# Completion wait for the output stores at the end of a four-layer GNN kernel (GCN, GIN, edge attention, SAGE)

A Trainium2 kernel in raw Bass, reviewed for correctness before it was run.

## The reference

~~~python
import numpy as np
import jax
import jax.numpy as jnp
def _softmax(x, axis=-1):
    return jax.nn.softmax(x, axis=axis)
def _gelu(x):
    return jax.nn.gelu(x, approximate=True)
def _silu(x):
    return jax.nn.silu(x)
def _sigmoid(x):
    return jax.nn.sigmoid(x)
def _layernorm(x, axis=-1, eps=1e-05):
    m = jnp.mean(x, axis=axis, keepdims=True)
    v = jnp.var(x, axis=axis, keepdims=True)
    return (x - m) / jnp.sqrt(v + eps)
def _scatter_add(tgt, idx, src, axis=0):
    return tgt.at[idx].add(src)
def _segment_sum(src, seg, n):
    return jax.ops.segment_sum(src, seg, n)
kernel_name = 'mk_gnn_preln_d4_gnn_r8_617a9c'
def setup_inputs(seed: int=0):
    np.random.seed(seed)
    _w = jnp.asarray
    def _rec_inputs():
        import jax
        import jax.numpy as jnp
        _gk = jax.random.key(seed)
        x = -0.000202 + 1 * jax.random.normal(jax.random.fold_in(_gk, 1), (6250, 128), jnp.float32)
        src = jax.random.randint(jax.random.fold_in(_gk, 2), (100000,), 0, 6250, jnp.int32)
        dst = jnp.minimum((6250 * jax.random.uniform(jax.random.fold_in(_gk, 3), (100000,)) ** 2.0).astype(jnp.int32), 49999)
        _o = jnp.argsort(dst, stable=True)
        src = src[_o]
        dst = dst[_o]
        edge_attr_128 = -8.513e-05 + 0.999844 * jax.random.normal(jax.random.fold_in(_gk, 12), (100000, 128), jnp.float32)
        edge_weight = jax.random.uniform(jax.random.fold_in(_gk, 14), (100000,), jnp.float32, 0.0, 1)
        edge_weight1 = jax.random.uniform(jax.random.fold_in(_gk, 15), (100000, 1), jnp.float32, 0.0, 0.999998)
        return (x, src, dst, edge_attr_128, edge_weight, edge_weight1)
    x, src, dst, edge_attr_128, edge_weight, edge_weight1 = _rec_inputs()
    def _L0_gnn_setup():
        import jax, jax.numpy as jnp
        import numpy as np
        N = 6250
        E = 100000
        D_IN = 128
        D_HID = 128
        NUM_LAYERS = 3
        def _gcn_layer(h, src, dst, norm, W, b, n):
            h = h @ W
            msg = h[src] * norm[:, None]
            out = jax.ops.segment_sum(msg, dst, num_segments=n)
            return out + b
        key = jax.random.key(seed)
        ks = jax.random.split(key, 8)
        x = jax.random.normal(ks[0], (N, D_IN), dtype=jnp.float32)
        edge_index = jax.random.randint(ks[1], (2, E), 0, N, dtype=jnp.int64)
        edge_weight = jnp.ones((E,), dtype=jnp.float32)
        def w(k, fi, fo):
            return jax.random.normal(k, (fi, fo), dtype=jnp.float32) * (1.0 / np.sqrt(fi))
        W0 = w(ks[2], D_IN, D_HID)
        b0 = jnp.zeros((D_HID,), dtype=jnp.float32)
        W1 = w(ks[3], D_HID, D_HID)
        b1 = jnp.zeros((D_HID,), dtype=jnp.float32)
        W2 = w(ks[4], D_HID, D_HID)
        b2 = jnp.zeros((D_HID,), dtype=jnp.float32)
        return {'x': x, 'edge_index': edge_index, 'edge_weight': edge_weight, 'W0': W0, 'b0': b0, 'W1': W1, 'b1': b1, 'W2': W2, 'b2': b2}
    _L0_gnn_all = _L0_gnn_setup()
    _L0_gnn_in = {k: v for k, v in _L0_gnn_all.items() if k in ('W0', 'b0', 'W1', 'b1', 'W2', 'b2')}
    del _L0_gnn_all
    def _L1_gnn_setup():
        import jax, jax.numpy as jnp
        import numpy as np
        EPS = 0.0
        key = jax.random.key(seed)
        kx, ke, kw, k1, k2 = jax.random.split(key, 5)
        N, E, D, H = (12500, 75000, 128, 128)
        x = jax.random.normal(kx, (N, D), dtype=jnp.float32)
        edge_index = jax.random.randint(ke, (2, E), 0, N, dtype=jnp.int64)
        edge_weight = jax.random.uniform(kw, (E,), dtype=jnp.float32)
        W1 = jax.random.normal(k1, (D, H), dtype=jnp.float32) * (1.0 / np.sqrt(D))
        b1 = jnp.zeros((H,), dtype=jnp.float32)
        W2 = jax.random.normal(k2, (H, D), dtype=jnp.float32) * (1.0 / np.sqrt(H))
        b2 = jnp.zeros((D,), dtype=jnp.float32)
        return {'x': x, 'edge_index': edge_index, 'edge_weight': edge_weight, 'W1': W1, 'b1': b1, 'W2': W2, 'b2': b2}
    _L1_gnn_all = _L1_gnn_setup()
    _L1_gnn_in = {k: v for k, v in _L1_gnn_all.items() if k in ('W1', 'b1', 'W2', 'b2')}
    del _L1_gnn_all
    def _L2_gnn_setup():
        import jax, jax.numpy as jnp
        import numpy as np
        import math
        NUM_HEADS = 8
        HEAD_DIM = 16
        SCALE = 1.0 / math.sqrt(HEAD_DIM)
        def _segment_softmax(logits, seg, num):
            m = jax.ops.segment_max(logits, seg, num_segments=num)
            m = jax.lax.stop_gradient(jnp.where(jnp.isfinite(m), m, 0.0))
            e = jnp.exp(logits - m[seg])
            den = jax.ops.segment_sum(e, seg, num_segments=num)
            den = jnp.where(den == 0, 1.0, den)
            return e / den[seg]
        key = jax.random.key(seed)
        ks = jax.random.split(key, 9)
        N, E, F = (6250, 80000, 128)
        node_h = jax.random.normal(ks[0], (N, F), jnp.float32)
        edge_h = jax.random.normal(ks[1], (E, F), jnp.float32)
        distance = jax.random.uniform(ks[2], (E, 1), jnp.float32, minval=0.1, maxval=1.0)
        src = jax.random.randint(ks[3], (E,), 0, N, jnp.int32)
        dst = jax.random.randint(ks[4], (E,), 0, N, jnp.int32)
        def lin(k):
            kw, kb = jax.random.split(k)
            W = jax.random.normal(kw, (F, F), jnp.float32) / math.sqrt(F)
            b = jax.random.normal(kb, (F,), jnp.float32) * 0.02
            return (W, b)
        Wq, bq = lin(ks[5])
        Wk, bk = lin(ks[6])
        Wv, bv = lin(ks[7])
        Wo, bo = lin(ks[8])
        lam = jnp.array(1.0, jnp.float32)
        return dict(node_h=node_h, edge_h=edge_h, distance=distance, Wq=Wq, bq=bq, Wk=Wk, bk=bk, Wv=Wv, bv=bv, Wo=Wo, bo=bo, lam=lam, src=src, dst=dst)
    _L2_gnn_all = _L2_gnn_setup()
    _L2_gnn_in = {k: v for k, v in _L2_gnn_all.items() if k in ('Wq', 'bq', 'Wk', 'bk', 'Wv', 'bv', 'Wo', 'bo', 'lam')}
    del _L2_gnn_all
    def _L3_gnn_setup():
        import jax, jax.numpy as jnp
        import numpy as np
        EPS = 1e-12
        key = jax.random.key(seed)
        k1, k2, k3, k4, k5 = jax.random.split(key, 5)
        N, E, D = (12500, 200000, 128)
        x = jax.random.normal(k1, (N, D), dtype=jnp.float32)
        edge_index = jax.random.randint(k2, (2, E), 0, N, dtype=jnp.int64)
        W_l = jax.random.normal(k3, (D, D), dtype=jnp.float32) * 0.05
        b_l = jax.random.normal(k4, (D,), dtype=jnp.float32) * 0.05
        W_r = jax.random.normal(k5, (D, D), dtype=jnp.float32) * 0.05
        return {'x': x, 'edge_index': edge_index, 'W_l': W_l, 'b_l': b_l, 'W_r': W_r}
    _L3_gnn_all = _L3_gnn_setup()
    _L3_gnn_in = {k: v for k, v in _L3_gnn_all.items() if k in ('W_l', 'b_l', 'W_r')}
    del _L3_gnn_all
    return {'x': x, 'src': src, 'dst': dst, 'edge_attr_128': edge_attr_128, 'edge_weight': edge_weight, 'edge_weight1': edge_weight1, 'L0_gnn_W0': _L0_gnn_in['W0'], 'L0_gnn_b0': _L0_gnn_in['b0'], 'L0_gnn_W1': _L0_gnn_in['W1'], 'L0_gnn_b1': _L0_gnn_in['b1'], 'L0_gnn_W2': _L0_gnn_in['W2'], 'L0_gnn_b2': _L0_gnn_in['b2'], 'L1_gnn_W1': _L1_gnn_in['W1'], 'L1_gnn_b1': _L1_gnn_in['b1'], 'L1_gnn_W2': _L1_gnn_in['W2'], 'L1_gnn_b2': _L1_gnn_in['b2'], 'L2_gnn_Wq': _L2_gnn_in['Wq'], 'L2_gnn_bq': _L2_gnn_in['bq'], 'L2_gnn_Wk': _L2_gnn_in['Wk'], 'L2_gnn_bk': _L2_gnn_in['bk'], 'L2_gnn_Wv': _L2_gnn_in['Wv'], 'L2_gnn_bv': _L2_gnn_in['bv'], 'L2_gnn_Wo': _L2_gnn_in['Wo'], 'L2_gnn_bo': _L2_gnn_in['bo'], 'L2_gnn_lam': _L2_gnn_in['lam'], 'L3_gnn_W_l': _L3_gnn_in['W_l'], 'L3_gnn_b_l': _L3_gnn_in['b_l'], 'L3_gnn_W_r': _L3_gnn_in['W_r']}
def reference(x, src, dst, edge_attr_128, edge_weight, edge_weight1, L0_gnn_W0, L0_gnn_b0, L0_gnn_W1, L0_gnn_b1, L0_gnn_W2, L0_gnn_b2, L1_gnn_W1, L1_gnn_b1, L1_gnn_W2, L1_gnn_b2, L2_gnn_Wq, L2_gnn_bq, L2_gnn_Wk, L2_gnn_bk, L2_gnn_Wv, L2_gnn_bv, L2_gnn_Wo, L2_gnn_bo, L2_gnn_lam, L3_gnn_W_l, L3_gnn_b_l, L3_gnn_W_r):
    import jax
    import jax.numpy as jnp
    def _L0_gnn_ref(x, edge_index, edge_weight, W0, b0, W1, b1, W2, b2):
        import jax, jax.numpy as jnp
        import numpy as np
        N = 6250
        E = 100000
        D_IN = 128
        D_HID = 128
        NUM_LAYERS = 3
        def _gcn_layer(h, src, dst, norm, W, b, n):
            h = h @ W
            msg = h[src] * norm[:, None]
            out = jax.ops.segment_sum(msg, dst, num_segments=n)
            return out + b
        n = x.shape[0]
        loop = jnp.arange(n, dtype=edge_index.dtype)
        src = jnp.concatenate([edge_index[0], loop])
        dst = jnp.concatenate([edge_index[1], loop])
        ew = jnp.concatenate([edge_weight, jnp.ones((n,), dtype=edge_weight.dtype)])
        deg = jax.ops.segment_sum(ew, dst, num_segments=n)
        dis = jnp.where(deg > 0, jax.lax.rsqrt(deg), 0.0)
        norm = dis[src] * ew * dis[dst]
        z = x
        for W, b in ((W0, b0), (W1, b1), (W2, b2)):
            z = _gcn_layer(z, src, dst, norm, W, b, n)
            z = jax.nn.relu(z)
        return z
    def _L1_gnn_ref(x, edge_index, edge_weight, W1, b1, W2, b2):
        import jax, jax.numpy as jnp
        import numpy as np
        EPS = 0.0
        N = x.shape[0]
        src, dst = (edge_index[0], edge_index[1])
        msg = edge_weight[:, None] * x[src]
        agg = jax.ops.segment_sum(msg, dst, num_segments=N)
        out = (1.0 + EPS) * x + agg
        h = jax.nn.relu(out @ W1 + b1)
        return h @ W2 + b2
    def _L2_gnn_ref(node_h, edge_h, distance, Wq, bq, Wk, bk, Wv, bv, Wo, bo, lam, src, dst):
        import jax, jax.numpy as jnp
        import numpy as np
        import math
        NUM_HEADS = 8
        HEAD_DIM = 16
        SCALE = 1.0 / math.sqrt(HEAD_DIM)
        def _segment_softmax(logits, seg, num):
            m = jax.ops.segment_max(logits, seg, num_segments=num)
            m = jax.lax.stop_gradient(jnp.where(jnp.isfinite(m), m, 0.0))
            e = jnp.exp(logits - m[seg])
            den = jax.ops.segment_sum(e, seg, num_segments=num)
            den = jnp.where(den == 0, 1.0, den)
            return e / den[seg]
        N = node_h.shape[0]
        q = (node_h @ Wq.T + bq).reshape(N, NUM_HEADS, HEAD_DIM)
        k = (edge_h @ Wk.T + bk).reshape(-1, NUM_HEADS, HEAD_DIM)
        v = (node_h @ Wv.T + bv).reshape(N, NUM_HEADS, HEAD_DIM)
        qs, qd = (q[src], q[dst])
        in_m = jnp.sum(qs * k, axis=-1)
        out_m = jnp.sum(qd * k, axis=-1)
        diag_m = jnp.sum(qs * qd, axis=-1)
        att = jnp.power(distance, lam)
        score = (_segment_softmax(in_m * SCALE, dst, N) + _segment_softmax(out_m * SCALE, dst, N) + _segment_softmax(diag_m * SCALE, dst, N)) * att
        h = jax.ops.segment_sum(score[..., None] * v[dst], dst, num_segments=N)
        h = h.reshape(N, NUM_HEADS * HEAD_DIM)
        out = h @ Wo.T + bo
        return jax.nn.leaky_relu(out, negative_slope=0.1)
    def _L3_gnn_ref(x, edge_index, W_l, b_l, W_r):
        import jax, jax.numpy as jnp
        import numpy as np
        EPS = 1e-12
        N = x.shape[0]
        src, dst = (edge_index[0], edge_index[1])
        msg_sum = jax.ops.segment_sum(x[src], dst, num_segments=N)
        deg = jax.ops.segment_sum(jnp.ones_like(dst, dtype=x.dtype), dst, num_segments=N)
        agg = msg_sum / jnp.maximum(deg, 1.0)[:, None]
        out = agg @ W_l.T + b_l + x @ W_r.T
        norm = jnp.sqrt(jnp.sum(out * out, axis=-1, keepdims=True))
        return out / jnp.maximum(norm, EPS)
    edge_index = jnp.stack([src, dst])
    h = jnp.maximum(_layernorm(x, axis=-1), 0.0)
    x = x + _L0_gnn_ref(h, edge_index, edge_weight, L0_gnn_W0, L0_gnn_b0, L0_gnn_W1, L0_gnn_b1, L0_gnn_W2, L0_gnn_b2)
    h = jnp.maximum(_layernorm(x, axis=-1), 0.0)
    x = x + _L1_gnn_ref(h, edge_index, edge_weight, L1_gnn_W1, L1_gnn_b1, L1_gnn_W2, L1_gnn_b2)
    h = jnp.maximum(_layernorm(x, axis=-1), 0.0)
    x = x + _L2_gnn_ref(h, edge_attr_128, edge_weight1, L2_gnn_Wq, L2_gnn_bq, L2_gnn_Wk, L2_gnn_bk, L2_gnn_Wv, L2_gnn_bv, L2_gnn_Wo, L2_gnn_bo, L2_gnn_lam, src, dst)
    h = jnp.maximum(_layernorm(x, axis=-1), 0.0)
    x = x + _L3_gnn_ref(h, edge_index, L3_gnn_W_l, L3_gnn_b_l, L3_gnn_W_r)
    return x
_drawn_inputs = setup_inputs
def setup_inputs(seed=0):
    import zlib
    import numpy as np
    out = dict(_drawn_inputs(seed))
    spreads = {'L0_gnn_b0': (0.0, 0.1),
     'L0_gnn_b1': (0.0, 0.1),
     'L0_gnn_b2': (0.0, 0.1),
     'L1_gnn_b1': (0.0, 0.516),
     'L1_gnn_b2': (0.0, 0.336)}
    factors = {'edge_attr_128': 4.721,
     'L2_gnn_Wq': 4.61,
     'L2_gnn_bq': 47.143,
     'L2_gnn_Wk': 4.7,
     'L2_gnn_bk': 64.0,
     'L2_gnn_bv': 8.0,
     'L2_gnn_bo': 21.367,
     'L3_gnn_W_l': 23.822,
     'L3_gnn_b_l': 64.0,
     'L3_gnn_W_r': 18.891}
    for name, (base, spread) in spreads.items():
        noise = np.random.default_rng([zlib.crc32(name.encode()), seed]).standard_normal(out[name].shape)
        drawn = base * np.exp(spread * noise) if base else spread * noise
        out[name] = jnp.asarray(drawn.astype(out[name].dtype))
    for name, factor in factors.items():
        out[name] = (out[name] * factor).astype(out[name].dtype)
    return out
~~~

## The kernel before

This version failed with a semaphore race:

~~~text
SemaphoreRace: SP (I-164178) waits for semaphore $145 out_lane0 >= 16, which can be met by SP (I-164146) (incremented it to 16) and also by SP (I-164170) (incremented it to 64): on hardware the wait may pass after either.
~~~

Parts that the change does not touch are left out, as marked.

~~~python
import math
from contextlib import ExitStack
import concourse.bass as bass
from concourse import mybir
F32 = mybir.dt.float32
BF16 = mybir.dt.bfloat16
I32 = mybir.dt.int32
ALU = mybir.AluOpType
ACT = mybir.ActivationFunctionType
AX = mybir.AxisListType
P = 128
D = 128
HEADS = 8
HEAD_DIM = D // HEADS
SCALE = 1.0 / math.sqrt(HEAD_DIM)
LN_EPS = 1e-5
NORM_EPS = 1e-12
SLOPE = 0.1
BIG = 1e30
PS_BANKS = 8
BANK = 512
GROUP = BANK // P
# ... lines 23 to 28 left out
class Engine:
    def __init__(self, name, done):
        self.name, self.done, self.count, self.queue, self.seen = name, done, 0, [], {}
    def do(self, instruction):
        self.count += 1
        self.queue.append(lambda e, f=instruction, s=self.done: f(e).then_inc(s, 1))
        return (self.done, self.count)
    def dma(self, instruction, semaphore):
        semaphore.count += 16
        self.queue.append(lambda e, f=instruction, s=semaphore.handle: f(e).then_inc(s, 16))
        return (semaphore.handle, semaphore.count)
    def wait(self, *tokens):
        for token in tokens:
            if token is None:
                continue
            handle, count = token
            if self.seen.get(id(handle), 0) < count:
                self.seen[id(handle)] = count
                self.queue.append(lambda e, h=handle, c=count: e.wait_ge(h, c))
class Lane:
    def __init__(self, handle):
        self.handle, self.count = handle, 0
def build(nc, x_in, src_in, dst_in, attr_in, ew_in, dist_in, W0, b0, W1, b1, W2, b2,
          G1, c1, G2, c2, Wq, bq, Wk, bk, Wv, bv, Wo, bo, lam, Wl, bl, Wr, out):
    N = x_in.shape[0]
    E = src_in.shape[0]
    NB = ceil_div(N, P)
    NP = NB * P
    LAST = N - (NB - 1) * P
    NT = ceil_div(E, P)
    OVER = NT * P - E
    QUADS = 4
    NS = ceil_div(NT + NB - 1, QUADS * GROUP) * QUADS * GROUP
    SR = ceil_div(NS, P)
    QS = NS // QUADS
    FIELDS = 6
    DST, BEFORE, AFTER, SRC, WEIGHT, DIST = range(FIELDS)
    ctx = ExitStack()
    with ctx:
        def sb(name, shape, dt=F32):
            return ctx.enter_context(nc.sbuf_tensor(name, shape, dt))
        def sem(name):
            return ctx.enter_context(nc.semaphore(name))
        def lane(name):
            return Lane(sem(name))
        VE = Engine("vector", sem("vector_done"))
        AE = Engine("scalar", sem("scalar_done"))
        PE = Engine("tensor", sem("tensor_done"))
        GE = Engine("gpsimd", sem("gpsimd_done"))
        SP = Engine("sync", sem("sync_done"))
        edge_tiles = nc.dram_tensor("edge_tiles", [NT, FIELDS * P], I32).ap()
        plan_rows = nc.dram_tensor("plan_rows", [2, SR * P], I32).ap()
        step_masks = nc.dram_tensor("step_masks", [3, SR * P, P], F32).ap()
        table = [nc.dram_tensor(f"table{i}", [NP, D], F32).ap() for i in range(2)]
# ... lines 83 to 85 left out
        X = sb("X", [P, NB, D])
        V = sb("V", [P, NB, D])
        ACCW = 3 * 3 * HEADS
        SOFT = 3 * HEADS
        work = sb("work", [P, max(QUADS * NB * ACCW, 2 * NB * D)])
        AGG = work[:, 0:NB * D].rearrange("p (b d) -> p b d", b=NB)
        Y = work[:, NB * D:2 * NB * D].rearrange("p (b d) -> p b d", b=NB)
# ... lines 93 to 100 left out
        WI = {n: i for i, n in enumerate(["W0", "W1", "W2", "G1", "G2", "Wq", "Wk", "Wv", "Wo", "Wl", "Wr"])}
        bias = sb("bias", [P, 9, P])
        BI = {n: i for i, n in enumerate(["b0", "b1", "b2", "c1", "c2", "bq", "bv", "bo", "bl"])}
# ... lines 104 to 112 left out
        SLOTS = 12
        HOTS = 4
        gath = sb("gath", [P, SLOTS, D])
        hot = sb("hot", [P, HOTS, P])
        NX = 14088
        pool = sb("pool", [P, NX])
        psum = ctx.enter_context(nc.psum_tensor("psum", [P, PS_BANKS, BANK], F32))
        slot_lane = [lane(f"slot{i}") for i in range(SLOTS)]
        setup_lane = [lane(f"setup{i}") for i in range(24)]
        table_lane = [lane(f"table_lane{i}") for i in range(4)]
        out_lane = [lane(f"out_lane{i}") for i in range(4)]
        iota_tok = GE.do(lambda e: e.iota(iota_f[:, :], pattern=[[1, P]], base=0, channel_multiplier=0,
                                          allow_small_or_imprecise_dtypes=True))
# ... lines 126 to 152 left out
        WHOLE = (NT - 1) * P
# ... lines 154 to 185 left out
        SP.wait(VE_x0)
        x_tok = SP.dma(lambda e: e.dma_start(X[0:LAST, NB - 1, :], x_in[(NB - 1) * P:N, :]), x_lane)
        w_lane = next(setup)
        for name, w in dict(W0=W0, W1=W1, W2=W2, G1=G1, G2=G2, Wq=Wq, Wk=Wk, Wv=Wv, Wo=Wo, Wl=Wl, Wr=Wr).items():
# ... lines 190 to 226 left out
        ROWS = o + 3 * NT
# ... lines 228 to 231 left out
        for name, dest in (("off", off_all), ("dgap", dgap_all)):
            for lo in range(0, NT, BANK):
# ... lines 234 to 236 left out
                VE.wait(t)
                copies.append(VE.do(lambda e, dest=dest, lo=lo, hi=hi, bank=bank: e.tensor_copy(
                    dest[:, lo:hi], psum[:, bank, 0:hi - lo])))
                bank += 1
# ... lines 241 to 276 left out
        for i in range(SR):
            rows_tok.append(GE.dma(lambda e, i=i: e.indirect_dma_start(
                out=step_rows[:, i, :], out_offset=None, in_=edge_tiles[:, :],
                in_offset=bass.IndirectOffsetOnAxis(ap=tile_idx[:, i:i + 1], axis=0),
# ... lines 281 to 352 left out
        PARTS = 4
        PER = BANK // PARTS
        SRW = SR * P
# ... lines 356 to 370 left out
        HB = 8
# ... lines 372 to 376 left out
        for s in range(NS):
# ... lines 378 to 381 left out
            PE.wait(t)
            pe_tok.append(PE.do(lambda e, s=s: e.matmul(
                psum[:, s // PER, (s % PER) * PARTS:(s % PER + 1) * PARTS], hot_b[:, s % HB, :], parts[:, s, :],
                start=True, stop=True)))
# ... lines 386 to 456 left out
        def dense(products, ready, post):
            PE.wait(*ready)
            for g, (lo, hi) in enumerate(groups):
                n = hi - lo
                moved = []
                for k, (source, _) in enumerate(products):
# ... lines 463 to 468 left out
                    bank_free[b] = AE.do(lambda e, b=b, n=n: e.activation(tr[:, b, 0:n * P], psum[:, b, 0:n * P], ACT.Copy))
                    moved.append(bank_free[b])
                PE.wait(bank_free[4 + g % 2], *moved)
                for i in range(n):
# ... lines 473 to 490 left out
        def aggregate(source, stored, weighted, agg_free):
# ... lines 492 to 511 left out
            for s in range(NS + 2):
                if s < NS:
                    gathered.append(gather(s))
                    hots.append(one_hot(s))
                    PE.wait(hots[s], gathered[s])
                    PE.wait(bank_free[s % 4])
                    mm.append(PE.do(lambda e, s=s: e.matmul(psum[:, s % 4, 0:D], hot[:, s % HOTS, :], gath[:, s % SLOTS, :],
                                                            start=True, stop=True)))
                if s >= 2:
# ... lines 521 to 530 left out
        def gcn_table(which):
            def post(g, lo, hi, view, t):
                VE.wait(t, dis_tok)
                t = VE.do(lambda e: e.tensor_tensor(Y[:, lo:hi, :], view, col_bc(dis, lo, hi), ALU.mult))
                stored.append(store_table(table[which], Y[:, lo:hi, :], g, lo, hi, t))
                return t
            return post
        for layer, (w, b) in enumerate((("W0", "b0"), ("W1", "b1"), ("W2", "b2"))):
            stored = []
            dense([(AGG, w)], [tok, wt_tok], gcn_table(layer % 2))
            end = aggregate(table[layer % 2], stored[-4:], True, [(PE.done, PE.count)])
            for lo, hi in groups:
                VE.wait(end)
# ... lines 544 to 560 left out
        def gin_hidden(g, lo, hi, view, t):
            VE.wait(t)
            t = VE.do(lambda e: e.tensor_tensor(Y[:, lo:hi, :], view, bias_of("c1", hi - lo), ALU.add))
            VE.wait(t)
            hidden.append(VE.do(lambda e: e.tensor_scalar(Y[:, lo:hi, :], Y[:, lo:hi, :], 0.0, None, ALU.max)))
            return t
        def gin_out(g, lo, hi, view, t):
            VE.wait(t)
            free = VE.do(lambda e: e.tensor_tensor(AGG[:, lo:hi, :], view, bias_of("c2", hi - lo), ALU.add))
            VE.wait(free)
            hidden.append(VE.do(lambda e: e.tensor_tensor(X[:, lo:hi, :], X[:, lo:hi, :], AGG[:, lo:hi, :], ALU.add)))
            return free
        hidden = []
# ... lines 574 to 578 left out
        def q_table(g, lo, hi, view, t):
# ... lines 580 to 583 left out
            stage_free[g % 4] = store_table(table[0], stage[:, g % 4, 0:n * P].rearrange("p (b d) -> p b d", b=n), g, lo, hi, t)
            stored.append(stage_free[g % 4])
            return t
        def v_nodes(g, lo, hi, view, t):
            VE.wait(t)
            v_tok.append(VE.do(lambda e: e.tensor_tensor(V[:, lo:hi, :], view, bias_of("bv", hi - lo), ALU.add)))
            return v_tok[-1]
        v_tok = []
        dense([(AGG, "Wq")], [tok], q_table)
        dense([(AGG, "Wv")], [tok], v_nodes)
        qv_done = [(PE.done, PE.count), (AE.done, AE.count), (VE.done, VE.count)] + stored[-4:]
        o = 0
        def take(n, *shape):
# ... lines 597 to 617 left out
        ROUNDS = QS // GROUP
        qd_lane = [lane(f"qdst{i}") for i in range(SLOT2)]
        at_lane = [lane(f"attr{i}") for i in range(SLOT2)]
        mask_lane = [lane(f"mask{i}") for i in range(2)]
        B_ATTR, B_QS, B_QD, B_K, B_LOGIT, B_END, B_SUM = range(7)
        VE.wait(*qv_done)
# ... lines 624 to 634 left out
        at_free = [None] * SLOT2
        count = 0
        hot_free = [None] * HOTS
        hots_used = 0
# ... lines 639 to 649 left out
        def fetch(r, q, n0):
            toks = []
            for j in range(GROUP):
# ... lines 653 to 668 left out
                c = SP.dma(load_attr, at_lane[n % SLOT2])
                toks.append((a, b, c))
            return toks
        n = 0
# ... lines 673 to 675 left out
            for q in range(QUADS):
                toks = fetch(r, q, n)
                g = n // GROUP
                two = g % 2
                PE.wait(free.get("b_attr"))
                for j in range(GROUP):
                    PE.wait(toks[j][2])
                    at_free[(n + j) % SLOT2] = ta = PE.do(lambda e, j=j, m=n + j: e.transpose(
                        psum[:, B_ATTR, j * P:(j + 1) * P], attr[:, m % SLOT2, :], ident[:, :]))
                PE.wait(free.get("b_qs"))
                for j in range(GROUP):
                    PE.wait(toks[j][0])
                    gs_free[(n + j) % SLOTS] = ts = PE.do(lambda e, j=j, m=n + j: e.transpose(
                        psum[:, B_QS, j * P:(j + 1) * P], q_src[:, m % SLOTS, :], ident[:, :]))
                PE.wait(free.get("b_qd"))
                for j in range(GROUP):
                    PE.wait(toks[j][1])
                    qd_free[(n + j) % SLOT2] = td = PE.do(lambda e, j=j, m=n + j: e.transpose(
                        psum[:, B_QD, j * P:(j + 1) * P], q_dst[:, m % SLOT2, :], ident[:, :]))
                AE.wait(ta, free.get(("attr_t", two)))
                ca = free["b_attr"] = AE.do(lambda e, two=two: e.activation(attr_t[:, two, :], psum[:, B_ATTR, :], ACT.Copy))
                AE.wait(ts, free.get(("qsrc_t", two)))
                cs = AE.do(lambda e, two=two: e.activation(qsrc_t[:, two, :], psum[:, B_QS, :], ACT.Copy))
                AE.wait(td, free.get(("qdst_t", two)))
                cd = free["b_qd"] = AE.do(lambda e, two=two: e.activation(qdst_t[:, two, :], psum[:, B_QD, :], ACT.Copy))
                PE.wait(ca, free.get("b_k"))
                tk = free[("attr_t", two)] = PE.do(lambda e, two=two: e.matmul(psum[:, B_K, :], weights[:, WI["Wk"], :],
                                                                               attr_t[:, two, :], start=True, stop=True))
                VE.wait(tk, cs, cd, free.get("prod"))
                p0 = VE.do(lambda e, two=two: e.scalar_tensor_tensor(prod[:, 0, :], psum[:, B_K, :], bk_col[:, 0:1],
                                                                     qsrc_t[:, two, :], ALU.add, ALU.mult))
                p1 = free["b_k"] = VE.do(lambda e, two=two: e.scalar_tensor_tensor(
                    prod[:, 1, :], psum[:, B_K, :], bk_col[:, 0:1], qdst_t[:, two, :], ALU.add, ALU.mult))
                p2 = VE.do(lambda e, two=two: e.tensor_tensor(prod[:, 2, :], psum[:, B_QS, :], qdst_t[:, two, :], ALU.mult))
                free["b_qs"] = free[("qsrc_t", two)] = free[("qdst_t", two)] = p2
                if q == 0:
                    PE.wait(free.get("b_logit"))
                for k, tk in enumerate((p0, p1, p2)):
                    PE.wait(tk)
                    th = PE.do(lambda e, k=k, q=q: e.matmul(psum[32 * q:32 * (q + 1), B_LOGIT, :], head_sum[:, k, :],
                                                            prod[:, k, :], start=(k == 0), stop=(k == 2),
                                                            tile_position=(0, 32 * q)))
                free["prod"] = th
                n += GROUP
            cur, old = r % 2, 1 - r % 2
            VE.wait(th, mask_tok)
            lt = free["b_logit"] = VE.do(lambda e, cur=cur: e.tensor_tensor(masks[:, cur, 0, :], psum[:, B_LOGIT, :],
                                                                             masks[:, cur, 0, :], ALU.add))
            VE.wait(free.get(("runs", cur)))
            t = VE.do(lambda e, cur=cur, old=old: e.tensor_copy(m_run[:, cur, 0:1], m_run[:, old, BANK:BANK + 1]))
            VE.wait(t, lt)
            t = VE.do(lambda e, cur=cur: e.tensor_tensor_scan(
                m_run[:, cur, 1:BANK + 1], masks[:, cur, 1, :], masks[:, cur, 0, :], m_run[:, cur, 0:1], ALU.add, ALU.max))
            VE.wait(t, free.get("expo"))
            t = VE.do(lambda e, cur=cur: e.tensor_tensor(masks[:, cur, 1, :], m_run[:, cur, 0:BANK], masks[:, cur, 1, :], ALU.add))
            te = VE.do(lambda e, cur=cur: e.tensor_tensor(expo[:, 0, :], masks[:, cur, 0, :], m_run[:, cur, 1:BANK + 1], ALU.subtract))
            VE.wait(t)
            t = VE.do(lambda e, cur=cur: e.tensor_tensor(masks[:, cur, 1, :], masks[:, cur, 1, :], m_run[:, cur, 1:BANK + 1], ALU.subtract))
            AE.wait(te)
            te = AE.do(lambda e: e.activation(expo[:, 0, :], expo[:, 0, :], ACT.Exp))
            AE.wait(t)
            tc = AE.do(lambda e, cur=cur: e.activation(masks[:, cur, 1, :], masks[:, cur, 1, :], ACT.Exp))
            VE.wait(te)
            tw = VE.do(lambda e, cur=cur: e.tensor_tensor(masks[:, cur, 2, :], expo[:, 0, :], masks[:, cur, 2, :], ALU.mult))
            VE.wait(tc)
            VE.do(lambda e, cur=cur, old=old: e.tensor_tensor_scan(den_run[:, cur, :], masks[:, cur, 1, :], expo[:, 0, :],
                                                                   den_run[:, old, BANK - 1:BANK], ALU.mult, ALU.add))
            VE.wait(tw)
            tn = VE.do(lambda e, cur=cur, old=old: e.tensor_tensor_scan(num_run[:, cur, :], masks[:, cur, 1, :], masks[:, cur, 2, :],
                                                                        num_run[:, old, BANK - 1:BANK], ALU.mult, ALU.add))
            free[("masks", mslot)] = free["expo"] = tn
            for j in range(GROUP):
                two = j % 2
                PE.wait(tn, free.get("b_end"))
                for k, run in enumerate((m_run[:, cur, 1:BANK + 1], den_run[:, cur, :], num_run[:, cur, :])):
                    tt = PE.do(lambda e, k=k, run=run, j=j: e.transpose(psum[:, B_END, k * P:(k + 1) * P],
                                                                        run[:, j * P:(j + 1) * P], ident[:, :]))
                AE.wait(tt, free.get(("ends", two)))
                tx = free["b_end"] = AE.do(lambda e, two=two: e.activation(ends[:, two, :], psum[:, B_END, 0:3 * P], ACT.Copy))
                values = ends[:, two, :].rearrange("p (k q c) -> p k q c", k=3, q=QUADS)
                for q in range(QUADS):
                    s = q * QS + r * GROUP + j
                    h = hots_used % HOTS
                    hots_used += 1
                    VE.wait(hot_free[h])
                    t = VE.do(lambda e, s=s, h=h: e.tensor_scalar(hot[:, h, :], iota_f[:, :], end_col[:, s:s + 1], None, ALU.is_equal))
                    if q == 0:
                        PE.wait(free.get("b_sum"))
                    PE.wait(t, tx)
                    ts = hot_free[h] = PE.do(lambda e, q=q, h=h, values=values: e.matmul(
                        psum[:, B_SUM, q * ACCW:(q + 1) * ACCW].rearrange("p (k c) -> p k c", k=3), hot[:, h, :],
                        values[:, :, q, 0:SOFT], start=True, stop=True))
                free[("ends", two)] = ts
                VE.wait(ts)
                for q in range(QUADS):
                    s = q * QS + r * GROUP + j
                    VE.wait(acc_tok)
                    def add(e, s=s, q=q):
                        b = e.value_load(plan_reg[0:1, 0, s:s + 1], min_val=0, max_val=NB - 1)
                        return e.tensor_tensor(soft_acc[:, q, bass.ds(b, 1), :], soft_acc[:, q, bass.ds(b, 1), :],
                                               psum[:, B_SUM, q * ACCW:(q + 1) * ACCW].rearrange("p (a c) -> p a c", a=1), ALU.add)
                    acc_tok = VE.do(add)
                free["b_sum"] = acc_tok
            free[("runs", cur)] = tt
        VE.wait(acc_tok)
        NC = NB * SOFT
        assert 4 * NC <= NX
        big_m = pool[:, 0:NC].rearrange("p (b c) -> p b c", b=NB)
        sum_d = pool[:, NC:2 * NC].rearrange("p (b c) -> p b c", b=NB)
        sum_n = pool[:, 2 * NC:3 * NC].rearrange("p (b c) -> p b c", b=NB)
        tmp3 = pool[:, 3 * NC:4 * NC].rearrange("p (b c) -> p b c", b=NB)
        def part(q, k):
            return soft_acc[:, q, :, k * SOFT:(k + 1) * SOFT]
        PE_end = (PE.done, PE.count)
        AE_end = (AE.done, AE.count)
        VE.wait(PE_end, AE_end)
        for q in range(QUADS):
            t = VE.do(lambda e, q=q: e.tensor_scalar(tmp3, part(q, 1), 0.5, -BIG, ALU.is_lt, ALU.mult))
            VE.wait(t)
            t = VE.do(lambda e, q=q: e.tensor_tensor(part(q, 0), part(q, 0), tmp3, ALU.add))
            VE.wait(t)
            if q == 0:
                t = VE.do(lambda e: e.tensor_copy(big_m, part(0, 0)))
            else:
                t = VE.do(lambda e, q=q: e.tensor_tensor(big_m, big_m, part(q, 0), ALU.max))
            VE.wait(t)
        for q in range(QUADS):
            t = VE.do(lambda e, q=q: e.tensor_tensor(part(q, 0), part(q, 0), big_m, ALU.subtract))
            AE.wait(t)
            t = AE.do(lambda e, q=q: e.activation(part(q, 0), part(q, 0), ACT.Exp))
            VE.wait(t)
            for k, total in ((1, sum_d), (2, sum_n)):
                if q == 0:
                    t = VE.do(lambda e, k=k, total=total: e.tensor_tensor(total, part(0, k), part(0, 0), ALU.mult))
                else:
                    t = VE.do(lambda e, q=q, k=k: e.tensor_tensor(tmp3, part(q, k), part(q, 0), ALU.mult))
                    VE.wait(t)
                    t = VE.do(lambda e, total=total: e.tensor_tensor(total, total, tmp3, ALU.add))
                VE.wait(t)
        t = VE.do(lambda e: e.scalar_tensor_tensor(sum_d, sum_d, 0.0, sum_d, ALU.is_equal, ALU.add))
        VE.wait(t)
        t = VE.do(lambda e: e.reciprocal(sum_d, sum_d))
        VE.wait(t)
        t = VE.do(lambda e: e.tensor_tensor(sum_n, sum_n, sum_d, ALU.mult))
        VE.wait(t)
        score = tmp3[:, :, 0:HEADS]
        t = VE.do(lambda e: e.tensor_tensor(score, sum_n[:, :, 0:HEADS], sum_n[:, :, HEADS:2 * HEADS], ALU.add))
        VE.wait(t)
        t = VE.do(lambda e: e.tensor_tensor(score, score, sum_n[:, :, 2 * HEADS:3 * HEADS], ALU.add))
        VE.wait(t)
        for lo, hi in groups:
            for b in range(lo, hi):
                tok = VE.do(lambda e, b=b: e.tensor_tensor(
                    V[:, b, :].rearrange("p (h d) -> p h d", h=HEADS), V[:, b, :].rearrange("p (h d) -> p h d", h=HEADS),
                    spread(score[:, b, :].rearrange("p (h a) -> p h a", a=1), 2, HEAD_DIM), ALU.mult))
        def attention_out(g, lo, hi, view, t):
            VE.wait(t)
            n = hi - lo
            st = stage[:, g % 4, 0:n * P].rearrange("p (b d) -> p b d", b=n)
            free = VE.do(lambda e: e.tensor_tensor(st, view, bias_of("bo", n), ALU.add))
            VE.wait(free)
            t = VE.do(lambda e: e.scalar_tensor_tensor(st, st, SLOPE, st, ALU.mult, ALU.max))
            VE.wait(t)
            hidden.append(VE.do(lambda e: e.tensor_tensor(X[:, lo:hi, :], X[:, lo:hi, :], st, ALU.add)))
            return free
        hidden = []
        bank_free = [(VE.done, VE.count)] * PS_BANKS
        dense([(V, "Wo")], [tok], attention_out)
        tok = hidden[-1]
        tok = layer_norm(Y, [tok])
        stored = [store_table(table[1], Y[:, lo:hi, :], g, lo, hi, tok) for g, (lo, hi) in enumerate(groups)]
        end = aggregate(table[1], stored[-4:], False, [tok])
        VE.wait(end)
        for lo, hi in groups:
            tok = VE.do(lambda e, lo=lo, hi=hi: e.tensor_tensor(AGG[:, lo:hi, :], AGG[:, lo:hi, :], col_bc(inv_cnt, lo, hi), ALU.mult))
        nrm = ln_shift
        square = pool[:, 8 * BANK:9 * BANK]
        def sage_out(g, lo, hi, view, t):
            VE.wait(t)
            n = hi - lo
            st = stage[:, g % 4, 0:n * P].rearrange("p (b d) -> p b d", b=n)
            sq = square[:, 0:n * P].rearrange("p (b d) -> p b d", b=n)
            free = VE.do(lambda e: e.tensor_tensor(st, view, bias_of("bl", n), ALU.add))
            VE.wait(free)
            t = VE.do(lambda e: e.tensor_tensor(sq, st, st, ALU.mult))
            VE.wait(t)
            t = VE.do(lambda e: e.tensor_reduce(nrm[:, lo:hi], sq, AX.X, ALU.add))
            VE.wait(t)
            t = VE.do(lambda e: e.tensor_scalar(nrm[:, lo:hi], nrm[:, lo:hi], NORM_EPS * NORM_EPS, None, ALU.max))
            AE.wait(t)
            t = AE.do(lambda e: e.activation(nrm[:, lo:hi], nrm[:, lo:hi], ACT.Sqrt))
            VE.wait(t)
            t = VE.do(lambda e: e.reciprocal(nrm[:, lo:hi], nrm[:, lo:hi]))
            VE.wait(t)
            t = VE.do(lambda e: e.tensor_tensor(st, st, col_bc(nrm, lo, hi), ALU.mult))
            VE.wait(t)
            t = VE.do(lambda e: e.tensor_tensor(X[:, lo:hi, :], X[:, lo:hi, :], st, ALU.add))
            SP.wait(t)
            whole = min(hi, NB - 1)
            if whole > lo:
                outs.append(SP.dma(lambda e: e.dma_start(out[lo * P:whole * P, :].rearrange("(b p) d -> p b d", p=P),
                                                         X[:, lo:whole, :]), out_lane[g % 4]))
            if hi == NB:
                outs.append(SP.dma(lambda e: e.dma_start(out[(NB - 1) * P:N, :], X[0:LAST, NB - 1, :]), out_lane[g % 4]))
            return free
        outs = []
        dense([(AGG, "Wl"), (Y, "Wr")], [tok], sage_out)
        SP.wait(*outs)
        block = ctx.enter_context(nc.Block())
        for engine in (VE, AE, PE, GE, SP):
            def emit(e, engine=engine):
                for instruction in engine.queue:
                    instruction(e)
            {"vector": block.vector, "scalar": block.scalar, "tensor": block.tensor, "gpsimd": block.gpsimd,
             "sync": block.sync}[engine.name](emit)
_NAMES = ["x", "src", "dst", "edge_attr_128", "edge_weight", "edge_weight1", "L0_gnn_W0", "L0_gnn_b0", "L0_gnn_W1",
          "L0_gnn_b1", "L0_gnn_W2", "L0_gnn_b2", "L1_gnn_W1", "L1_gnn_b1", "L1_gnn_W2", "L1_gnn_b2", "L2_gnn_Wq",
          "L2_gnn_bq", "L2_gnn_Wk", "L2_gnn_bk", "L2_gnn_Wv", "L2_gnn_bv", "L2_gnn_Wo", "L2_gnn_bo", "L2_gnn_lam",
          "L3_gnn_W_l", "L3_gnn_b_l", "L3_gnn_W_r"]
def kernel(**inputs):
    import numpy as np
    import concourse.bacc as bacc
    from concourse.bass_utils import run_bass_kernel_spmd
    nc = bacc.Bacc("TRN2", target_bir_lowering=False, num_devices=1)
    arrays, args = {}, []
    for name in _NAMES:
        a = np.ascontiguousarray(inputs[name])
        if a.ndim == 0:
            a = a.reshape(1)
        arrays[name] = a
        args.append(nc.dram_tensor(name, a.shape, mybir.dt.from_np(a.dtype), kind="ExternalInput").ap())
    out = nc.dram_tensor("out", arrays["x"].shape, F32, kind="ExternalOutput").ap()
    build(nc, *args, out)
    result = run_bass_kernel_spmd(nc, [arrays], core_ids=[0])
    return result.results[0]["out"]
~~~

## The change

The last dense layer stores each normalised group of node blocks to `out` as soon as it is ready, spreading the stores over four semaphores `out_lane[g % 4]`. Rather than collecting one token per store and waiting on each, the Sync engine now waits once per lane for the lane's final count. Several stores of one lane may then be in flight together, and the kernel still ends only when all of them have landed.

~~~diff
--- before.py
+++ after.py
@@ -872,16 +872,15 @@
             t = VE.do(lambda e: e.tensor_tensor(X[:, lo:hi, :], X[:, lo:hi, :], st, ALU.add))
             SP.wait(t)
             whole = min(hi, NB - 1)
             if whole > lo:
-                outs.append(SP.dma(lambda e: e.dma_start(out[lo * P:whole * P, :].rearrange("(b p) d -> p b d", p=P),
-                                                         X[:, lo:whole, :]), out_lane[g % 4]))
+                SP.dma(lambda e: e.dma_start(out[lo * P:whole * P, :].rearrange("(b p) d -> p b d", p=P),
+                                                         X[:, lo:whole, :]), out_lane[g % 4])
             if hi == NB:
-                outs.append(SP.dma(lambda e: e.dma_start(out[(NB - 1) * P:N, :], X[0:LAST, NB - 1, :]), out_lane[g % 4]))
+                SP.dma(lambda e: e.dma_start(out[(NB - 1) * P:N, :], X[0:LAST, NB - 1, :]), out_lane[g % 4])
             return free
-        outs = []
         dense([(AGG, "Wl"), (Y, "Wr")], [tok], sage_out)
-        SP.wait(*outs)
+        SP.wait(*[(lane.handle, lane.count) for lane in out_lane])
         block = ctx.enter_context(nc.Block())
         for engine in (VE, AE, PE, GE, SP):
             def emit(e, engine=engine):
                 for instruction in engine.queue:
~~~

## The check

The check is the build for the chip, then a run in the instruction-level simulator with its race detector on. The run must end, and the outputs must be finite and agree with the reference within bounds. The ways it can end:

A. it passes
B. a data race: two accesses to the same memory (SBUF, PSUM or DRAM) that nothing orders, a PSUM bank conflict among them
C. a semaphore race: a wait that different increments can meet, or an increment or clear that is not ordered with a wait and can change what the wait sees
D. deadlock or hang: instructions wait on each other for ever, whether the build finds the cycle, the simulator stops, or the run times out
E. NaN or inf turns up in an output or on the way
F. wrong values: finite, but they differ from the reference by more than the check allows
G. a read of memory that was never written or still holds another tile's data, or an access out of bounds
H. the build refuses the kernel: no space, an operand or instruction that the hardware rules do not allow, or a check of the builder such as low-precision accumulation
I. the chip stops the program with an error

## The review, before the run

**Output lane counts.** N = 6250 gives NB = 49 and LAST = 106. With four blocks per group there are 13 groups.
- Groups 0 to 11 take `if whole > lo` and issue one store each.
- Group 12 has lo = 48, hi = 49 and whole = 48, so it issues only the `X[0:LAST, NB - 1, :]` store.
- Lane 0 receives g = 0, 4, 8, 12 and reaches 64. Lanes 1, 2 and 3 receive three stores each and reach 48. The old report agrees, with I-164146 at 16 and I-164170 at 64.

**The old fault.** The token list made Sync wait for lane 0 >= 16 with four unordered stores in flight, so any of them could satisfy it. The Trainium skill's DMA page warns of this: completions are not FIFO, and DMAs sharing a semaphore can fill each other's count.

**The new wait.** `SP.wait(*[(lane.handle, lane.count) for lane in out_lane])` asks for 64, 48, 48 and 48. Each is the sum of all increments the lane ever gets, so no subset meets it, and passing it means every store landed. Landing order no longer matters.

**Emission.** `lane.count` is read after `dense(...)` has queued all stores. The comprehension variable shadows `def lane` only locally. `seen` holds no earlier entry for these handles, so all four waits are emitted. No `outs` reference remains in `sage_out` or after it.

**Precedent for the detector.** `gcn_table` stores 13 groups through `store_table`, and `aggregate` is given `stored[-4:]`. Those are apparently the last tokens of the four table lanes, with several stores of a lane in flight. The previous run passed those waits and reached the end of the Sync queue, so the detector appears to accept a wait for a lane's full total.

**Data ordering of the stores.** `SP.wait(t)` follows the final add into X[:, lo:hi, :]. Later Vector work touches other column ranges of X. The destination rows are disjoint (0 to 6143, then 6144 to 6249) and cover all of `out`. Safe.

**Scratch reuse in `sage_out`.** `stage[:, g % 4]` returns after four groups, and the intervening `VE.wait(free)` calls wait on larger Vector counts, which cover the earlier read. `free` is the only reader of the PSUM view. `square` at pool columns 4096 to 4607 is safe if `tr` and `stage` lie below it; their definitions are not shown.

**Attention banks.** B_LOGIT is written in separate 32-partition quadrants with `start=(k == 0)`. The skill's PSUM page makes the cleared region bank by quadrant, so the four accumulations do not disturb each other. B_SUM uses 4 × 72 = 288 columns with single-shot matmuls. B_K, B_QS, B_QD and B_END are each guarded by a `free` token.

**Attention numerics.** The max scan computes (mask + previous) max logit. Invalid edges sit at -1e30, and the first valid edge multiplies their sum by exp(-1e30) = 0. Any quad that holds an end for a node has a denominator of at least 1, so the 0.5 test separates absent quads. A node without edges gives 0 / 1. The signs and operand order of the scans, leaky ReLU and norm clamp match the reference.

**Deadlock.** The totals are reachable, and Sync waits only on stores already issued ahead of it in its own queue.

**Least trusted place.** The previous run stopped at this final wait, so nothing shows that the outputs were ever compared. The plan setup, the segment ends at quad boundaries, the weight transposes and `inv_cnt` lie partly in omitted lines. Those are where a finite but wrong value could hide. The arithmetic shown is mostly fp32, and no mismatch was found in it.

Chances: A 0.73, B 0.03, C 0.05, D 0.01, E 0.02, F 0.13, G 0.01, H 0.01, I 0.01

Forecast: A

## The result

The version passed the check.

## Why

The two runs decide the main point. The earlier version stopped on "waits for semaphore $145 out_lane0 >= 16", which the store that brought the lane to 16 and the one that brought it to 64 could both meet. The change touches only how Sync waits for the output stores, and the new version passes.

**Why the new wait holds.** `SP.wait(*[(lane.handle, lane.count) for lane in out_lane])` asks each lane for everything it will ever receive. With 49 node blocks in groups of four there are 13 groups. Groups 0 to 11 issue one store each. Group 12 has lo = 48 and whole = 48, so only the 106-row tail store is issued. Lane 0 therefore takes groups 0, 4, 8 and 12 and ends at 64, which agrees with the tool's "incremented it to 64". The other lanes take three stores and end at 48. While any store on a lane has not fully landed, some of its 16 increments are missing and the lane is short of its total, so no order of completion passes the wait early.

**Why it is emitted with the right numbers.** `lane.count` grows inside `Engine.dma` while `dense(...)` queues the stores, and the list is built after that call. Built before it, every count would be 0. The test `self.seen.get(id(handle), 0) < count` would then drop all four waits, and no wait in Sync's queue would hold the end for the stores (not run). Asking one lane for 80 would never be met (not run). Asking lane 0 for 48 would again be a value that different sets of three stores could reach (not run).

**What orders the stored data.** `SP.wait(t)` follows the last Vector add into `X[:, lo:hi, :]`. Each call of `sage_out` has its own `lo`, `hi` and `whole`, so the queued lambdas keep their own bounds. Rows 0 to 6143 and 6144 to 6249 cover `out` once, and no later group writes the columns of X that an earlier store is still reading.

**Scratch in the same function.** Each group's `VE.wait(free)` names a Vector count above those of every earlier group. The last reads of `stage` and `square` have therefore finished before they are written again.

**The rest of the kernel.** The earlier run says nothing of the values, because it stopped at a race. The passing run shows that the four layers agree with the reference within the bounds on the inputs it used. It also shows that the detector found nothing else to report, the table lanes included.

**What is not settled.** The runs do not show by what margin the values agree. They do not show whether other graphs would expose the segment handling at quad boundaries. Several definitions are left out above, such as `store_table`, `groups` and the step plan, so their correctness rests on the pass and not on reading.

## On a chip

The final wait should carry over: the Trainium skill's page "DMA: Bandwidth & Descriptors" says that stores sharing a semaphore may fill each other's count, and a lane's full total leaves no room for that, provided the semaphores start at 0. Whether the outputs stay within the bounds on a chip is not shown by any run above.

## The review in hindsight

The forecast was right. The step that decided it was the count per lane: "Each is the sum of all increments the lane ever gets, so no subset meets it". It was checked against the 16 and 64 of the old report instead of being taken from the look of the change. Reading `lane.count` after `dense(...)` and noting that `seen` had no earlier entry closed another way for the wait to be wrong or missing.

The argument from precedent was weighed fairly. The table lanes had been waited for by `stored[-4:]` in a run that got as far as the output lanes, and the word "apparently" marked that `store_table` was not shown.

One statement is firmer than its support: "Any quad that holds an end for a node has a denominator of at least 1". It depends on how the masks and segment ends are built, which lies in omitted lines. The review does place its remaining doubt there, and the pass bears out the values for the inputs used. Its 0.13 for wrong values was a reasonable reserve, since the earlier run had not shown any comparison of outputs.

## What to carry to other kernels

When several DMAs in flight share a semaphore, a wait for part of the total can be met by the wrong one, so check that the wait asks for the sum of all increments issued on that semaphore and that no further DMA on it can be issued before all of those increments have landed, or that each DMA in flight has its own semaphore. In a change to such a wait, count the increments per semaphore over every trip, the short last group included, and check that the total is read after the last DMA has been queued. A report that stops at a race leaves the values unproved, so read the numerics afresh once the race is gone.
